# A change to a kernel

A Trainium2 kernel in raw Bass. Each change is traced through the code before it is run; then its result is given, and at the end why.

## The inputs

The reference program's inputs, by name, type and shape:

~~~text
x: float32 [4, 256, 256]
ctx_512: float32 [4, 256, 64]
L0_xattn_W0: float32 [8, 64, 32]
L0_xattn_a_self0: float32 [8, 32]
L0_xattn_a_neigh0: float32 [8, 32]
L0_xattn_b0: float32 [8, 32]
L0_xattn_W1: float32 [8, 256, 32]
L0_xattn_a_self1: float32 [8, 32]
L0_xattn_a_neigh1: float32 [8, 32]
L0_xattn_b1: float32 [8, 32]
L0_ffn_gate_w: float32 [16, 256]
L0_ffn_w_gate: float32 [16, 256, 176]
L0_ffn_w_up: float32 [16, 256, 176]
L0_ffn_w_down: float32 [16, 176, 256]
L0_ffn_sw_gate: float32 [256, 352]
L0_ffn_sw_up: float32 [256, 352]
L0_ffn_sw_down: float32 [352, 256]
L1_xattn_Wq: float32 [2048, 256]
L1_xattn_w_kc_q: float32 [16, 128, 192]
L1_xattn_w_kc_kv: float32 [16, 128, 64]
L1_xattn_W_qr: float32 [16, 192, 64]
L1_xattn_W_kr: float32 [16, 64, 64]
L1_xattn_Wo: float32 [256, 2048]
L1_ffn_w13: float32 [1408, 256]
L1_ffn_w2: float32 [256, 704]
L1_ffn_norm_w: float32 [704]
~~~

## The kernel

This version passes the check below. Parts that the changes do not touch are left out, as marked.

~~~python
from contextlib import ExitStack
import numpy as np
import concourse.bass as bass
from concourse import mybir
F32 = mybir.dt.float32
F16 = mybir.dt.float16
BF16 = mybir.dt.bfloat16
U32 = mybir.dt.uint32
ALU = mybir.AluOpType
ACT = mybir.ActivationFunctionType
AX_X = mybir.AxisListType.X
P = 128
B, S, D = 4, 256, 256
T = B * S
NT = T // P
TB = S // P
KT = D // P
CD = 64
# ... lines 19 to 21 left out
AH, AK, AQ, AR = 16, 128, 192, 64
HID = 704
# ... lines 24 to 45 left out
def build(nc, a, out):
    ctx = ExitStack()
    with ctx:
# ... lines 49 to 52 left out
        bank = [ctx.enter_context(nc.psum_tensor(f"bank{i}", [P, 512], F32)) for i in range(8)]
        X = sb("X", [P, NT, D])
        ident = sb("ident", [P, P])
        identh = sb("identh", [P, P], BF16)
# ... lines 57 to 62 left out
        xln = sb("xln", [P, TB, D])
        Nw = sb("Nw", [P, KT, AH * CD])
        Pw = sb("Pw", [P, AH // 2, D])
# ... lines 66 to 166 left out
        kvr = sb("kvr", [P, NT, 2, CD])
        w13f = arena[:, 0:KT * 2 * HID].rearrange("p (k n) -> p k n", k=KT)
        w2f = arena[:, 2816:2816 + 6 * D].rearrange("p (k n) -> p k n", k=6)
        before = place[0]
        disp = at([NT, E, CAP], dt=F16)
        place[0] = before
        w13p = at([3, KT, 2 * HID], dt=BF16)
        w2p = at([3, 6, D], dt=BF16)
# ... lines 175 to 178 left out
        qT = work[:, spare:spare + 2048].rearrange("p (j s) -> p j s", j=AH // 2)
        E2 = work[:, spare + 2048:spare + 4096].rearrange("p (f t h s) -> p f t h s", f=2, t=TB, h=2)
        ET2 = arena[:, 12288:14336].rearrange("p (f h t s) -> p f h t s", f=2, h=2, t=TB)
        cxT = arena[:, 14336:16384].rearrange("p (j s) -> p j s", j=AH // 2)
        xT3 = arena[:, 16384:16896].rearrange("p (k s) -> p k s", k=KT)
        kvb = sb("kvb", [P, TB, CD])
# ... lines 185 to 188 left out
        def piece(shape, dt=F32):
            n = int(np.prod(shape)) // (1 if dt is F32 else 2)
            lo = spot[0]
            spot[0] += n
            assert spot[0] <= 4352 or lo >= 4352 + HID and spot[0] <= 8192
            x = arena[:, lo:spot[0]]
            x = x if dt is F32 else x.bitcast(dt)
            names = "abcd"[:len(shape)]
            return x.rearrange(f"p ({' '.join(names)}) -> p {' '.join(names)}", **dict(zip(names[1:], shape[1:])))
        r1 = piece([HID])
        r2 = piece([HID])
        gated = piece([HID])
        tmp2 = piece([HID])
        tmp1 = piece([D])
        q1 = piece([2, D], BF16)
        q1T = piece([2, KT * P], BF16)
        q2T = piece([2, 6 * P], BF16)
# ... lines 206 to 211 stand in the diff
        fstat = sb("fstat", [P, B, 6])
        fveps = sb("fveps", [P, B, TB])
        fnow = sb("fnow", [P, 6])
        amax1 = sb("amax1", [P, 1])
        amax2 = sb("amax2", [P, 1])
        scl1 = sb("scl1", [P, 1])
# ... lines 218 to 221 left out
        unround = sb("unround", [P, 1])
# ... lines 223 to 239 left out
        st_out = [sem(f"st_out{g}") for g in range(2)]
        st_eout = [sem(f"st_eout{g}") for g in range(2)]
        st_z = sem("st_z")
        consts_ready = sem("consts_ready")
# ... lines 244 to 311 left out
        kvb_ready = sem("kvb_ready")
        l2_veps = sem("l2_veps")
        l2_rstd = sem("l2_rstd")
        l2_xln = sem("l2_xln")
        l2_T_mm = sem("l2_T_mm")
        l2_T_evac = sem("l2_T_evac")
        q_mm = sem("q_mm")
        q_evac = sem("q_evac")
        sc_mm = sem("sc_mm")
# ... lines 321 to 329 left out
        cx_evac = sem("cx_evac")
        o_mm = sem("o_mm")
        x3_ready = sem("x3_ready")
        wsplit_ready = sem("wsplit_ready")
        w13_part = sem("w13_part")
        f_veps = sem("f_veps")
        f_rstd = sem("f_rstd")
        f_q1 = sem("f_q1")
        f_q1T_mm = sem("f_q1T_mm")
        f_q1T = sem("f_q1T")
        f_a_mm = sem("f_a_mm")
        f_r_ready = sem("f_r_ready")
        f_g_ready = sem("f_g_ready")
        f_sq_ready = sem("f_sq_ready")
# ... lines 344 to 346 left out
        f_t2 = sem("f_t2")
        f_q2 = sem("f_q2")
        f_q2T_mm = sem("f_q2T_mm")
        f_q2T = sem("f_q2T")
        f_o_mm = sem("f_o_mm")
        f_out = sem("f_out")
        act_step = sem("act_step")
        f_relu = sem("f_relu")
        dve_step = sem("dve_step")
        pool_step = sem("pool_step")
        zero_ready = sem("zero_ready")
        big_ready = sem("big_ready")
# ... lines 359 to 364 stand in the diff
            sp.sem_inc(st_out[0], 16)
            sp.sem_inc(st_out[1], 16)
            sp.sem_inc(st_eout[0], 16)
            sp.sem_inc(st_eout[1], 16)
            rows_of = a["x"].rearrange("(t p) d -> p t d", p=P)
            def load_rows(g):
                sp.dma_start(X[:, g * TB:(g + 1) * TB, :], rows_of[:, g * TB:(g + 1) * TB, :]).then_inc(ld_x[g], 16)
            sp.dma_start(ident[:, :], a["ident"]).then_inc(ld_ident, 16)
# ... lines 373 to 413 left out
            sp.dma_start(w2f[0:HID - 5 * P, 5, :], a["w2T"][5 * P:HID, :]).then_inc(ld_w13, 16)
# ... lines 415 to 417 left out
            for e in range(E + 2):
# ... lines 419 to 421 left out
                if e >= 2:
                    sp.wait_ge(exo_ready, e - 2 + 1 + 1)
# ... lines 424 to 433 stand in the diff
            sp.wait_ge(st_eout[1], 16 * (E // 2) + 16)
            sp.wait_ge(st_z, 16)
        @block.tensor
        def _(pe):
            pe.sem_inc(q_mm, 1)
            pe.sem_inc(et2_mm, 1)
            pe.sem_inc(cx_mm, 1)
            pe.sem_inc(exd_mm, 1)
            pe.sem_inc(o_mm, 1)
            pe.sem_inc(f_q2T_mm, 1)
            pe.sem_inc(f_o_mm, 1)
# ... lines 445 to 680 left out
            for e in range(E + 2):
# ... lines 682 to 689 left out
                if 1 <= e <= E:
# ... lines 691 to 694 left out
                    for j in range(2):
                        mm = pe.transpose(bank[2 + g][0:IH, j * CAP:(j + 1) * CAP], midr[:, g, j * IH:(j + 1) * IH],
                                          ident[:, :])
                    mm.then_inc(ext_mm, 1)
                if e >= 2:
# ... lines 700 to 705 left out
                                       start=j == 0, stop=j == 1)
# ... lines 707 to 726 stand in the diff
                for h in range(2):
                    if h == 0:
                        pe.wait_ge(et2_act, b * 8 + j + 1)
                    else:
                        pe.wait_ge(et2_dve, b * 8 + j + 1)
                    for t in range(TB):
                        for m in range(TB):
                            c = m * S + t * P
                            mm = pe.transpose(bank[2 + h][:, c:c + P], E2[:, j % 2, t, h, m * P:(m + 1) * P],
# ... lines 736 to 742 stand in the diff
                            pe.wait_ge(ex2_ready, b * 32 + (4 * j + 2 * h - 1))
                        r = slice(h * CD, (h + 1) * CD)
                        mm = pe.matmul(bank[h][:, t * S:(t + 1) * S], qT[r, j, t * P:(t + 1) * P], keyT[r, b, :],
                                       start=True, stop=True, tile_position=(h * CD, 0))
# ... lines 747 to 768 stand in the diff
                pe.wait_ge(kvT_ready, 2 * b)
                for t in range(TB):
                    mm = pe.transpose(bank[6][:, t * P:(t + 1) * P],
                                      kvr[:, b * TB + t, :, :].rearrange("p a c -> p (a c)"), ident[:, :])
# ... lines 773 to 778 left out
            for c in range(2):
# ... lines 780 to 790 left out
                if c == 1:
                    pe.wait_ge(kvT_ready, 2 * B)
                    att_ln_transposes(0)
                pe.wait_ge(shm_ready, n)
                for t in range(4):
                    pe.wait_ge(shd_add, max(c * 4 + t - 1, 0))
                    for i in range(3):
                        m = min(P, IS - i * P)
                        mm = pe.matmul(bank[4 + t % 2][:, 0:D], smid[0:m, i, t * P:(t + 1) * P], swd[0:m, i, :],
# ... lines 800 to 897 stand in the diff
            act.sem_inc(q_evac, 1)
            act.sem_inc(ex2_ready, 1)
            act.sem_inc(et2_act, 1)
            act.sem_inc(f_q2, 1)
            act.sem_inc(f_q2T, 1)
# ... lines 903 to 907 left out
            def mix_taken(what, dst, src):
                act.wait_ge(mix_mm, MIX[what])
                act.activation(dst, src, ACT.Copy).then_inc(mix_evac, 1)
# ... lines 911 to 1001 left out
            for q in range(4):
# ... lines 1003 to 1005 left out
                act.activation(dst, src, ACT.Copy).then_inc(n_evac, 1)
            for n in range(0, 8, 2):
                act.wait_ge(disp_mm, n + 1)
                act.activation(xgT[:, 0, n // 2 * 512:(n // 2 + 1) * 512], bank[n % 2][:, :],
                               ACT.Copy).then_inc(disp_evac, 1)
                act.wait_ge(disp_mm, n + 2)
                act.activation(xgT[:, 1, n // 2 * 512:(n // 2 + 1) * 512], bank[1][:, :],
                               ACT.Copy).then_inc(disp_evac, 1)
            for e in range(E + 2):
# ... lines 1015 to 1019 left out
                if e >= 2:
                    act.wait_ge(exd_mm, e - 1 + 1)
                    act.wait_ge(st_eout[e % 2], (e - 2) // 2 * 16 + 16)
# ... lines 1023 to 1036 stand in the diff
                act.activation(ET2[:, j % 2, 0, :, :].rearrange("p t s -> p (t s)"), bank[2][:, :],
                               ACT.Copy).then_inc(et2_act, 1)
            def att_exp(b, j, first=False):
                if not first:
                    act.wait_ge(et2_mm, b * 16 + (2 * j - 2) + 1)
                    act.wait_ge(ri2_ready, b * 8 + j)
                for h in range(2):
                    act.wait_ge(mx_ready, b * 16 + (2 * j + h + 1))
                    for t in range(TB):
# ... lines 1046 to 1077 stand in the diff
            for c in range(2):
                for i in range(3):
# ... lines 1080 to 1083 left out
                    if n < B:
                        act.wait_ge(kvT_mm, n + 1)
# ... lines 1086 to 1142 stand in the diff
            dve.sem_inc(et2_dve, 1)
            dve.sem_inc(exm_ready, 1)
            dve.sem_inc(cx_evac, 1)
            dve.sem_inc(f_g_ready, 1)
            dve.sem_inc(f_out, 1)
            dve.sem_inc(ri2_ready, 1)
            steps = [0]
            def link(ins, base=0, alone=False):
                steps[0] += 1
                ins.then_inc(dve_step, 1)
                count = base + steps[0]
                if alone:
                    count = dve.to_reg(count)
                    dve.wait_ge(consts_ready, 1)
                dve.wait_ge(dve_step, count)
            def row(b, t):
                return X[:, bass.ds(b * TB + t, 1), :].rearrange("p o d -> p (o d)")
            def layernorm_stats(b, base, veps_sem, keep_at=None):
                stats, var = (mv[:, :, :], veps[:, :]) if keep_at is None else (
                    fstat[:, keep_at, 0:4].rearrange("p (t c) -> p t c", t=TB), fveps[:, keep_at, :])
                for t in range(TB):
                    link(dve.bn_stats(bnst[:, t, :], row(b, t)), base, not isinstance(b, int))
                link(dve.bn_aggr(stats[:, 0, :], bnst[:, 0, :]), base, not isinstance(b, int))
                link(dve.bn_aggr(stats[:, 1, :], bnst[:, 1, :]), base)
                dve.tensor_scalar(var, stats[:, :, 1], LN_EPS, None, ALU.add).then_inc(veps_sem, 1)
# ... lines 1168 to 1372 left out
            def att_ln_apply(b):
                dve.wait_ge(l2_rstd, b + 1)
                for t in range(TB):
                    dve.tensor_scalar(xln[:, t, :], row(b, t), mv[:, t, 0:1], rstd[:, t:t + 1], ALU.subtract,
                                      ALU.mult).then_inc(l2_xln, 1)
# ... lines 1378 to 1389 left out
            for c in range(2):
                for i in range(3):
# ... lines 1392 to 1394 left out
                    dve.tensor_tensor(smid[0:rows, i, :], sgs[0:rows, :], bank[2 + n % 2][0:rows, :],
                                      ALU.mult).then_inc(shm_ready, 1)
# ... lines 1397 to 1402 left out
                for t in range(4):
                    dve.wait_ge(shd_mm, c * 4 + t + 1)
                    dve.tensor_tensor(X[:, c * 4 + t, :], X[:, c * 4 + t, :], bank[4 + t % 2][:, 0:D],
                                      ALU.add).then_inc(shd_add, 1)
# ... lines 1407 to 1409 left out
                if c == 0:
                    dve.wait_ge(shd_add, 4)
                    layernorm_stats(0, base, l2_veps)
# ... lines 1413 to 1419 stand in the diff
                dve.tensor_copy(ET2[:, j % 2, 1, :, :].rearrange("p t s -> p (t s)"),
                                bank[3][:, :]).then_inc(et2_dve, 1)
            def att_max(b, j, first=False):
                if not first:
                    dve.wait_ge(ex2_ready, b * 32 + (4 * j - 4) + 1)
                for h in range(2):
                    dve.wait_ge(sc_mm, b * 16 + (2 * j + h + 1))
                    dve.tensor_reduce(nmx[:, j % 2, h, :], bank[h][:, :].rearrange("p (t s) -> p t s", t=TB),
                                      AX_X, ALU.max, negate=True).then_inc(mx_ready, 1)
# ... lines 1429 to 1435 stand in the diff
                    dve.wait_ge(en2_ready, b * 32 + (4 * j - 4) + 1)
# ... lines 1437 to 1476 stand in the diff
                link(dve.reciprocal(scl2[:, :], is2[:, g:g + 1]), base)
# ... lines 1478 to 1575 stand in the diff
            pool.wait_ge(consts_ready, 1)
            def root(count, veps_sem, rstd_sem, src=None, dst=None):
                pool.wait_ge(veps_sem, count)
                src = veps[:, :] if src is None else src
                dst = rstd[:, :] if dst is None else dst
                pool.tensor_tensor(dst, src, half[:, 0:src.shape[1]], ALU.pow).then_inc(rstd_sem, 1)
            def outer_rows(k):
# ... lines 1583 to 1586 left out
                for odd in range(2):
                    pool.tensor_scalar(selfs[:, k % 2, odd, :], parts[:, :], pickrow[:, 2 + 2 * odd:3 + 2 * odd],
                                       pickrow[:, 3 + 2 * odd:4 + 2 * odd], ALU.mult, ALU.add).then_inc(outer_ready, 1)
                pool.tensor_scalar(neighs[:, k % 2, :], parts[:, :], pickrow[:, 7:8], pickrow[:, 6:7], ALU.mult,
                                   ALU.add).then_inc(outer_ready, 1)
# ... lines 1592 to 1597 left out
            def elu(k):
# ... lines 1599 to 1604 left out
                if k >= B:
                    pool.wait_ge(h_ready, k + 1)
                    xb = X[:, (k - B) * TB:(k - B + 1) * TB, :]
# ... lines 1608 to 1657 left out
            for t in range(NT):
                if t == 6:
                    root(1, l2_veps, l2_rstd)
                for k in range(TOPK):
                    pool.indirect_dma_start(out=gath[:, t * TOPK + k, :], out_offset=None, in_=eout[:, :],
                                            in_offset=bass.IndirectOffsetOnAxis(ap=idx[:, t, k:k + 1], axis=0),
                                            ).then_inc(g_ld[t], 16)
            def normalise(b, j):
                pool.wait_ge(ri2_ready, b * 8 + (j + 1) + 1)
                for t in range(TB):
                    for h in range(2):
                        pool.tensor_scalar(E2[:, j % 2, t, h, :], E2[:, j % 2, t, h, :],
                                           R2[:, j % 2, h, t:t + 1], 1.0, ALU.mult,
# ... lines 1671 to 1706 stand in the diff
    pos = np.arange(S, dtype=np.float32)
    inv = (np.float32(1.0) / np.float32(10000.0) ** (np.arange(0, CD, 2, dtype=np.float32) / np.float32(CD)))
# ... lines 1709 to 1756 left out
~~~

## The check

Each version is built for the chip and then run in the instruction-level simulator with its race detector on. The run must end, and the outputs must be finite and agree with the reference within bounds. A version can fail by a data race, a semaphore race, a deadlock, NaN or inf, wrong values, a read of memory that it has not written, or a refusal by the build. The simulator fills memory that was never written with NaN and refuses most reads of bytes that still belong to an earlier tile.

## Change 1, to the kernel above

~~~diff
--- before.py
+++ after.py
@@ -206,6 +206,7 @@
         spot[0] = 4352 + HID
         q2 = piece([2, HID], BF16)
         yt = piece([2, D])
+        xf = piece([D])
         weighed = piece([HID])
         is1 = sb("is1", [P, 2])
         is2 = sb("is2", [P, 2])
@@ -359,6 +360,15 @@
         ld_gu = [sem(f"ld_gu{i}") for i in range(NW)]
         ld_dn = [sem(f"ld_dn{i}") for i in range(NW)]
         g_ld = [sem(f"g_ld{i}") for i in range(8)]
+        CHUNKS = ((0, 256), (256, 256), (512, HID - 512))
+        def in_bank(n, c):
+            return bank[6] if n < NT - 2 else bank[(3 * (n - NT + 2) + c) % 5]
+        def query_bank(b, i):
+            return bank[5 if b else 6 + i % 2]
+        def side_bank(n):
+            return bank[7 if n < NT - 2 else 6 if n == NT - 2 else 5]
+        def ff_steps(s):
+            return [(s - 8 - 4 * n, n) for n in range(NT - 2) if 2 <= s - 8 - 4 * n <= 9]
         block = ctx.enter_context(nc.Block())
         @block.sync
         def _(sp):
@@ -424,10 +434,9 @@
                     sp.dma_start(eout[(e - 2) * CAP:(e - 1) * CAP, :], eoS[:, e % 2, :]).then_inc(st_eout[e % 2], 16)
                     if e - 2 + NW < E:
                         load_down(e - 2 + NW)
-            with sp.Fori(0, B) as b:
-                for t in range(TB):
-                    sp.wait_ge(f_out, b * TB + (t + 1) + 1)
-                    sp.dma_start(out[bass.ds(b * S + t * P, P), :], yt[:, t, :]).then_inc(st_out[t], 16)
+            for n in range(NT):
+                sp.wait_ge(f_out, n + 1 + 1)
+                sp.dma_start(out[n * P:(n + 1) * P, :], yt[:, n % TB, :]).then_inc(st_out[n % TB], 16)
             sp.wait_ge(st_out[0], 16 * B + 16)
             sp.wait_ge(st_out[1], 16 * B + 16)
             sp.wait_ge(st_eout[0], 16 * (E // 2) + 16)
@@ -707,20 +716,20 @@
                     mm.then_inc(exd_mm, 1)
             def att_ln_transposes(b):
                 pe.wait_ge(l2_xln, b * 2 + 2)
-                pe.wait_ge(q_evac, b * 8 + 1)
+                pe.wait_ge(q_evac, b * 4 + 1)
+                pe.wait_ge(x3_ready, max(b, 1))
                 for k in range(KT):
                     for t in range(TB):
                         c = k * S + t * P
-                        mm = pe.transpose(bank[6][:, c:c + P], xln[:, t, k * P:(k + 1) * P], ident[:, :])
+                        mm = pe.transpose(bank[5 if b else 6][:, c:c + P], xln[:, t, k * P:(k + 1) * P], ident[:, :])
                 mm.then_inc(l2_T_mm, 1)
-            def att_queries(b, j, first=False):
+            def att_queries(b, i):
                 pe.wait_ge(l2_T_evac, b + 1)
-                pe.wait_ge(q_evac, b * 8 + max(j, 1))
-                if j % 2 == 1 and not first:
-                    pe.wait_ge(x3_ready, b)
-                for k in range(KT):
-                    mm = pe.matmul(bank[6 + j % 2][:, 0:S], Nw[:, k, j * P:(j + 1) * P], xT3[:, k, :],
-                                   start=k == 0, stop=k == 1)
+                pe.wait_ge(q_evac, b * 4 + i + 1 if b else max(i, 1))
+                for j in (2 * i, 2 * i + 1):
+                    for k in range(KT):
+                        mm = pe.matmul(query_bank(b, i)[:, j % 2 * S:(j % 2 + 1) * S], Nw[:, k, j * P:(j + 1) * P],
+                                       xT3[:, k, :], start=k == 0, stop=k == 1)
                 mm.then_inc(q_mm, 1)
             def att_back_transposes(b, j):
                 pe.wait_ge(en2_ready, b * 32 + (4 * j + 4) + 1)
@@ -736,7 +745,7 @@
                                               ident[:, :])
                     mm.then_inc(et2_mm, 1)
             def att_scores(b, j, first=False):
-                pe.wait_ge(q_evac, b * 8 + (j + 1) + 1)
+                pe.wait_ge(q_evac, b * 4 + j // 2 + 2)
                 for t in range(TB):
                     for h in range(2):
                         if t == 0 and not first:
@@ -747,22 +756,22 @@
                         if t == TB - 1:
                             mm.then_inc(sc_mm, 1)
             def att_context(b, j):
-                pe.wait_ge(cx_evac, b * 8 + max(j, 1))
+                pe.wait_ge(cx_evac, b * 8 + j + 1)
                 pe.wait_ge(kvb_ready, b + 1)
                 pe.wait_ge(et2_act, b * 8 + (j + 1) + 1)
                 pe.wait_ge(et2_dve, b * 8 + (j + 1) + 1)
                 for h in range(2):
                     for m in range(TB):
-                        mm = pe.matmul(bank[4 + j % 2][h * CD:(h + 1) * CD, 0:S], kvb[:, m, :],
+                        mm = pe.matmul(bank[4][h * CD:(h + 1) * CD, 0:S], kvb[:, m, :],
                                        ET2[:, j % 2, h, m, :], start=m == 0, stop=m == 1,
                                        tile_position=(0, h * CD))
                 mm.then_inc(cx_mm, 1)
             def att_output(b, last=False):
                 pe.wait_ge(cx_evac, b * 8 + 8 + 1)
-                pe.wait_ge(q_evac, b * 8 + (8 if last else 16) + 1)
+                pe.wait_ge(q_evac, b * 4 + (4 if last else 8) + 1)
                 for t in range(TB):
                     for j in range(AH // 2):
-                        mm = pe.matmul(bank[7][:, t * D:(t + 1) * D], cxT[:, j, t * P:(t + 1) * P], Pw[:, j, :],
+                        mm = pe.matmul(bank[5][:, t * D:(t + 1) * D], cxT[:, j, t * P:(t + 1) * P], Pw[:, j, :],
                                        start=j == 0, stop=j == AH // 2 - 1)
                 mm.then_inc(o_mm, 1)
             def kv_transposes(b):
@@ -800,98 +809,94 @@
                                        start=i == 0, stop=i == 2)
                     mm.then_inc(shd_mm, 1)
                     if c == 1:
-                        att_queries(0, 2 * t, first=True)
-                        att_queries(0, 2 * t + 1, first=True)
+                        att_queries(0, t)
             pe.wait_ge(shd_add, NT)
-            trs = bank[6][:, :].bitcast(BF16)
-            def ff_in_transposes(n, g, first=False):
+            def ff_in_transposes(n):
                 pe.wait_ge(f_q1, n + 1)
-                if not first:
-                    pe.wait_ge(f_q1T, n)
-                    pe.wait_ge(f_q2T, n - 1)
+                pe.wait_ge(f_q1T, n)
+                if n < NT - 2:
+                    pe.wait_ge(f_out, max(n, 1))
+                if n == NT - 2:
+                    pe.wait_ge(f_g_ready, 3 * (NT - 2))
+                if n == NT - 1:
+                    pe.wait_ge(x3_ready, B + 1)
+                trs = side_bank(n)[:, :].bitcast(BF16)
                 for k in range(KT):
-                    mm = pe.transpose(trs[:, k * P:(k + 1) * P], q1[:, g, k * P:(k + 1) * P], identh[:, :])
+                    mm = pe.transpose(trs[:, k * P:(k + 1) * P], q1[:, n % TB, k * P:(k + 1) * P], identh[:, :])
                 mm.then_inc(f_q1T_mm, 1)
-            def ff_in(n, g):
+            def ff_in(n, c):
+                lo, w = CHUNKS[c]
                 pe.wait_ge(f_q1T, n + 1)
-                pe.wait_ge(f_g_ready, max(n, 1) if isinstance(n, int) else n)
-                for u in range(2):
-                    for lo, w, bk, c in ((0, 512, u, 0), (512, HID - 512, 2, u * (HID - 512))):
-                        i = 0
-                        for part in range(3):
-                            for k in range(KT):
-                                mm = pe.matmul(bank[3 * g + bk][:, c:c + w], q1T[:, g, k * P:(k + 1) * P],
-                                               w13p[:, part, k, u * HID + lo:u * HID + lo + w],
-                                               start=i == 0, stop=i == 5)
-                                i += 1
+                if n < NT - 2 and n + c > 0:
+                    pe.wait_ge(f_g_ready, 3 * n + c)
+                if n >= NT - 2 and c == 0:
+                    pe.wait_ge(x3_ready, B + 1)
+                if n == NT - 1 and c == 2:
+                    pe.wait_ge(f_g_ready, 3 * n - 2)
+                i = 0
+                for part in range(3):
+                    for k in range(KT):
+                        both = w13p[:, part, k, :].rearrange("p (u n) -> p u n", u=2)
+                        mm = pe.matmul(in_bank(n, c)[:, 0:2 * w].rearrange("p (u n) -> p u n", u=2),
+                                       q1T[:, n % TB, k * P:(k + 1) * P], both[:, :, lo:lo + w],
+                                       start=i == 0, stop=i == 5)
+                        i += 1
                 mm.then_inc(f_a_mm, 1)
-            def ff_back_transposes(n, g):
+            def ff_back_transposes(n):
                 pe.wait_ge(f_q2, n + 1 + 1)
-                pe.wait_ge(f_q1T, min(n + 3, NT) if isinstance(n, int) else n + 3)
+                pe.wait_ge(f_q2T, n + 1)
+                pe.wait_ge(f_out, n + 1 if n < NT - 2 else NT - 1)
+                pe.wait_ge(f_q1T, n + 2 if n < NT - 3 else n + 1)
+                trs = side_bank(n)[:, :].bitcast(BF16)
                 for k in range(6):
                     m = min(P, HID - k * P)
-                    mm = pe.transpose(trs[0:m, k * P:(k + 1) * P], q2[:, g, k * P:k * P + m], identh[:, :])
+                    mm = pe.transpose(trs[0:m, (k + 2) * P:(k + 3) * P], q2[:, n % TB, k * P:k * P + m], identh[:, :])
                 mm.then_inc(f_q2T_mm, 1)
-            def ff_out(n, g):
+            def ff_out(n):
                 pe.wait_ge(f_q2T, n + 1 + 1)
-                pe.wait_ge(f_out, n + 1)
                 for k in range(6):
                     m = min(P, HID - k * P)
                     for part in range(3):
-                        mm = pe.matmul(bank[7][:, 0:D], q2T[0:m, g, k * P:(k + 1) * P], w2p[0:m, part, k, :],
-                                       start=k == 0 and part == 0, stop=k == 5 and part == 2)
+                        mm = pe.matmul(side_bank(n)[:, D:2 * D], q2T[0:m, n % TB, k * P:(k + 1) * P],
+                                       w2p[0:m, part, k, :], start=k == 0 and part == 0, stop=k == 5 and part == 2)
                 mm.then_inc(f_o_mm, 1)
             att_scores(0, 0, first=True)
             att_scores(0, 1)
-            for b in range(B - 1):
-                for j in range(2, AH // 2):
-                    att_back_transposes(b, j - 2)
-                    att_scores(b, j)
-                    att_context(b, j - 2)
-                    if j == 3:
-                        att_ln_transposes(b + 1)
-                    if j >= 4:
-                        att_queries(b + 1, 2 * j - 8)
-                        att_queries(b + 1, 2 * j - 7)
-                for j in range(2):
-                    att_back_transposes(b, j + 6)
-                    att_scores(b + 1, j)
-                    att_context(b, j + 6)
-                att_output(b)
-            for j in range(2, AH // 2 + 2):
-                att_back_transposes(B - 1, j - 2)
-                if j < AH // 2:
-                    att_scores(B - 1, j)
-                att_context(B - 1, j - 2)
-                if j == 5:
-                    ff_in_transposes(0, 0, first=True)
-                if j == 7:
-                    pe.wait_ge(f_q1T, 1)
-                    ff_in_transposes(1, 1, first=True)
             pe.wait_ge(wsplit_ready, 1)
             pe.wait_ge(w13_part, 3)
-            ff_in(0, 0)
-            att_output(B - 1, last=True)
-            ff_in(1, 1)
-            ff_in_transposes(2, 0)
-            ff_back_transposes(0, 0)
-            ff_in(2, 0)
-            ff_in_transposes(3, 1)
-            pe.wait_ge(x3_ready, B + 1)
-            ff_out(0, 0)
-            with pe.Fori(1, B - 1) as b:
-                for t in range(TB):
-                    ff_back_transposes(b * TB + (t - 1), 1 - t)
-                    ff_in(b * TB + (t + 1), 1 - t)
-                    ff_out(b * TB + (t - 1), 1 - t)
-                    ff_in_transposes(b * TB + (t + 2), t)
-            ff_back_transposes(NT - 3, 1)
-            ff_in(NT - 1, 1)
-            ff_out(NT - 3, 1)
-            ff_back_transposes(NT - 2, 0)
-            ff_out(NT - 2, 0)
-            ff_back_transposes(NT - 1, 1)
-            ff_out(NT - 1, 1)
+            for s in range(2, B * 8 + 2):
+                b, j = divmod(s, 8)
+                att_back_transposes((s - 2) // 8, (s - 2) % 8)
+                if b < B:
+                    att_scores(b, j)
+                for i, n in ff_steps(s):
+                    if i == 3:
+                        ff_in_transposes(n)
+                    elif i == 8:
+                        ff_back_transposes(n)
+                    elif i == 9:
+                        ff_out(n)
+                att_context((s - 2) // 8, (s - 2) % 8)
+                if j == 3 and b < B - 1:
+                    att_ln_transposes(b + 1)
+                if j >= 4 and b < B - 1:
+                    att_queries(b + 1, j - 4)
+                if j == 1 and b > 0:
+                    att_output(b - 1, last=b == B)
+                for i, n in ff_steps(s):
+                    if 3 <= i <= 5:
+                        ff_in(n, i - 3)
+            ff_back_transposes(NT - 3)
+            ff_out(NT - 3)
+            ff_in_transposes(NT - 2)
+            for c in range(3):
+                ff_in(NT - 2, c)
+            ff_in_transposes(NT - 1)
+            for c in range(3):
+                ff_in(NT - 1, c)
+            for n in (NT - 2, NT - 1):
+                ff_back_transposes(n)
+                ff_out(n)
         @block.scalar
         def _(act):
             act.sem_inc(exo_ready, 1)
@@ -1023,14 +1028,15 @@
                     act.activation(eoS[:, e % 2, :], bank[4 + e % 2][:, 0:D], ACT.Copy).then_inc(exo_ready, 1)
             def att_ln_evac(b):
                 act.wait_ge(l2_T_mm, b + 1)
-                act.wait_ge(q_mm, b * 8 + 1)
-                act.activation(xT3[:, :, :].rearrange("p k s -> p (k s)"), bank[6][:, :],
+                act.wait_ge(q_mm, b * 4 + 1)
+                act.activation(xT3[:, :, :].rearrange("p k s -> p (k s)"), bank[5 if b else 6][:, :],
                                ACT.Copy).then_inc(l2_T_evac, 1)
-            def att_query_evac(b, j, first=False):
-                act.wait_ge(q_mm, b * 8 + (j + 1) + 1)
-                if not first:
-                    act.wait_ge(sc_mm, b * 16 + (2 * j + 2 - 16))
-                act.activation(qT[:, j, :], bank[6 + j % 2][:, 0:S], ACT.Copy).then_inc(q_evac, 1)
+            def att_query_evac(b, i):
+                act.wait_ge(q_mm, b * 4 + i + 1 + 1)
+                if b > 0:
+                    act.wait_ge(sc_mm, b * 16 + (4 * i + 4 - 16))
+                act.activation(qT[:, 2 * i:2 * i + 2, :].rearrange("p j s -> p (j s)"), query_bank(b, i)[:, :],
+                               ACT.Copy).then_inc(q_evac, 1)
             def att_back_evac(b, j):
                 act.wait_ge(et2_mm, b * 16 + (2 * j + 1) + 1)
                 act.wait_ge(cx_mm, b * 8 + max(j, 1))
@@ -1046,32 +1052,37 @@
                         act.activation(E2[:, j % 2, t, h, :], bank[h][:, t * S:(t + 1) * S], ACT.Exp,
                                        bias=nmx[:, j % 2, h, t:t + 1],
                                        accum_out=S2[:, j % 2, h, t:t + 1]).then_inc(ex2_ready, 1)
-            trs = bank[6][:, :].bitcast(BF16)
-            def ff_in_evac(n, g, first=False):
+            def ff_in_evac(n):
                 act.wait_ge(f_q1T_mm, n + 1)
-                if not first:
-                    act.wait_ge(f_a_mm, n - 1)
-                act.activation(q1T[:, g, :], trs[:, 0:KT * P], ACT.Copy).then_inc(f_q1T, 1)
-            def ff_relu(n, g, first=False):
-                if not first:
+                if n >= 2:
+                    act.wait_ge(f_a_mm, 3 * (n - 1))
+                trs = side_bank(n)[:, :].bitcast(BF16)
+                act.activation(q1T[:, n % TB, :], trs[:, 0:KT * P], ACT.Copy).then_inc(f_q1T, 1)
+            def ff_relu(n, c):
+                lo, w = CHUNKS[c]
+                if n > 0:
                     act.wait_ge(f_sq_ready, n)
-                act.wait_ge(f_a_mm, n + 1)
-                act.wait_ge(f_g_ready, n + 1)
-                for lo, w, bk in ((0, 512, 0), (512, HID - 512, 2)):
-                    act.activation(r1[:, lo:lo + w], bank[3 * g + bk][:, 0:w], ACT.Relu,
-                                   scale=is1[:, g:g + 1]).then_inc(f_relu, 1)
-                act.wait_ge(f_relu, n * 2 + 2)
-                act.activation(r2[:, :], r1[:, :], ACT.Square).then_inc(f_r_ready, 1)
+                    act.wait_ge(f_g_ready, 3 * (n - 1) + c + 1)
+                act.wait_ge(f_a_mm, 3 * n + c + 1)
+                act.activation(r1[:, lo:lo + w], in_bank(n, c)[:, 0:w], ACT.Relu,
+                               scale=is1[:, n % TB:n % TB + 1]).then_inc(f_relu, 1)
+                act.wait_ge(f_relu, 3 * n + c + 1)
+                act.activation(r2[:, lo:lo + w], r1[:, lo:lo + w], ACT.Square).then_inc(f_r_ready, 1)
             def ff_square(n):
-                act.wait_ge(f_g_ready, n + 1 + 1)
+                act.wait_ge(f_g_ready, 3 * n + 3)
                 act.activation(r1[:, :], gated[:, :], ACT.Square, accum_out=ms[:, :]).then_inc(f_sq_ready, 1)
-            def ff_integers(n, g):
+            def ff_integers(n):
                 act.wait_ge(f_t2, n + 1)
-                act.activation(q2[:, g, :], tmp2[:, :], ACT.Identity, bias=unround[:, :]).then_inc(f_q2, 1)
-            def ff_back_evac(n, g):
+                if n >= 2:
+                    act.wait_ge(f_q2T_mm, n)
+                act.activation(q2[:, n % TB, :], tmp2[:, :], ACT.Identity, bias=unround[:, :]).then_inc(f_q2, 1)
+            def ff_back_evac(n):
                 act.wait_ge(f_q2T_mm, n + 1 + 1)
-                act.activation(q2T[:, g, 0:5 * P], trs[:, 0:5 * P], ACT.Copy).then_inc(act_step, 1)
-                act.activation(q2T[0:HID - 5 * P, g, 5 * P:6 * P], trs[0:HID - 5 * P, 5 * P:6 * P],
+                if n >= 2:
+                    act.wait_ge(f_o_mm, n)
+                trs = side_bank(n)[:, :].bitcast(BF16)
+                act.activation(q2T[:, n % TB, 0:5 * P], trs[:, 2 * P:7 * P], ACT.Copy).then_inc(act_step, 1)
+                act.activation(q2T[0:HID - 5 * P, n % TB, 5 * P:6 * P], trs[0:HID - 5 * P, 7 * P:8 * P],
                                ACT.Copy).then_inc(f_q2T, 1)
             act.wait_ge(zero_ready, 2)
             n = 0
@@ -1086,57 +1097,44 @@
                         act.activation(keyT[:, n, :], bank[6][:, 0:S], ACT.Copy).then_inc(kvT_ready, 2)
                     n += 1
             att_ln_evac(0)
-            for j in range(AH // 2):
-                att_query_evac(0, j, first=True)
+            for i in range(AH // 4):
+                att_query_evac(0, i)
             att_exp(0, 0, first=True)
             att_exp(0, 1, first=True)
             act.wait_ge(combined, 1)
-            for b in range(B - 1):
-                for j in range(2, AH // 2):
-                    att_back_evac(b, j - 2)
+            for s in range(2, B * 8 + 2):
+                b, j = divmod(s, 8)
+                for i, n in ff_steps(s):
+                    if 4 <= i <= 6:
+                        ff_relu(n, i - 4)
+                    elif i == 8:
+                        ff_integers(n)
+                att_back_evac((s - 2) // 8, (s - 2) % 8)
+                if b < B:
                     att_exp(b, j)
-                    if j == 3:
-                        att_ln_evac(b + 1)
-                    if j >= 4:
-                        att_query_evac(b + 1, 2 * j - 8)
-                        att_query_evac(b + 1, 2 * j - 7)
-                for j in range(2):
-                    att_back_evac(b, j + 6)
-                    att_exp(b + 1, j)
-            for j in range(2, AH // 2 + 2):
-                att_back_evac(B - 1, j - 2)
-                if j < AH // 2:
-                    att_exp(B - 1, j)
-                if j == 5:
-                    ff_in_evac(0, 0, first=True)
-                if j == 7:
-                    ff_in_evac(1, 1, first=True)
-            ff_relu(0, 0, first=True)
-            ff_square(0)
-            ff_relu(1, 1)
-            ff_in_evac(2, 0)
-            ff_integers(0, 0)
-            ff_square(1)
-            ff_back_evac(0, 0)
-            ff_relu(2, 0)
-            ff_in_evac(3, 1)
-            ff_integers(1, 1)
-            with act.Fori(1, B - 1) as b:
-                for t in range(TB):
-                    n = b * TB + t
-                    ff_square(n)
-                    ff_back_evac(b * TB + (t - 1), 1 - t)
-                    ff_relu(b * TB + (t + 1), 1 - t)
-                    ff_in_evac(b * TB + (t + 2), t)
-                    ff_integers(n, t)
-            ff_square(NT - 2)
-            ff_back_evac(NT - 3, 1)
-            ff_relu(NT - 1, 1)
-            ff_integers(NT - 2, 0)
-            ff_square(NT - 1)
-            ff_back_evac(NT - 2, 0)
-            ff_integers(NT - 1, 1)
-            ff_back_evac(NT - 1, 1)
+                for i, n in ff_steps(s):
+                    if i == 3:
+                        ff_in_evac(n)
+                    elif i == 6:
+                        ff_square(n)
+                    elif i == 8:
+                        ff_back_evac(n)
+                if j == 3 and b < B - 1:
+                    att_ln_evac(b + 1)
+                if j >= 4 and b < B - 1:
+                    att_query_evac(b + 1, j - 4)
+            ff_relu(NT - 3, 2)
+            ff_square(NT - 3)
+            ff_integers(NT - 3)
+            ff_back_evac(NT - 3)
+            for n in (NT - 2, NT - 1):
+                ff_in_evac(n)
+                for c in range(3):
+                    ff_relu(n, c)
+                ff_square(n)
+            for n in (NT - 2, NT - 1):
+                ff_integers(n)
+                ff_back_evac(n)
         @block.vector
         def _(dve):
             dve.sem_inc(x3_ready, 1)
@@ -1413,7 +1411,7 @@
             dve.engine_nop().then_inc(wsplit_ready, 1)
             dve.engine_nop().then_inc(combined, 1)
             def att_keys(b):
-                dve.tensor_copy(kvb[:, :, :], kvr[:, bass.ds(b * TB, TB), 0, :]).then_inc(kvb_ready, 1)
+                dve.tensor_copy(kvb[:, :, :], kvr[:, b * TB:(b + 1) * TB, 0, :]).then_inc(kvb_ready, 1)
             def att_back_evac(b, j):
                 dve.wait_ge(et2_mm, b * 16 + (2 * j + 2) + 1)
                 dve.wait_ge(cx_mm, b * 8 + max(j, 1))
@@ -1429,7 +1427,7 @@
             def att_context_evac(b, j):
                 dve.wait_ge(cx_mm, b * 8 + (j + 1) + 1)
                 dve.wait_ge(o_mm, b + 1)
-                dve.tensor_copy(cxT[:, j, :], bank[4 + j % 2][:, 0:S]).then_inc(cx_evac, 1)
+                dve.tensor_copy(cxT[:, j, :], bank[4][:, 0:S]).then_inc(cx_evac, 1)
             def att_inverse(b, j, first=False):
                 dve.wait_ge(ex2_ready, b * 32 + (4 * j + 4) + 1)
                 if not first:
@@ -1437,40 +1435,39 @@
                 dve.reciprocal(R2[:, j % 2, :, :], S2[:, j % 2, :, :]).then_inc(ri2_ready, 1)
             def att_add(b):
                 dve.wait_ge(o_mm, b + 1 + 1)
-                xb = X[:, bass.ds(b * TB, TB), :].rearrange("p t d -> p (t d)")
-                dve.tensor_tensor(xb, xb, bank[7][:, :], ALU.add).then_inc(x3_ready, 1)
+                xb = X[:, b * TB:(b + 1) * TB, :].rearrange("p t d -> p (t d)")
+                dve.tensor_tensor(xb, xb, bank[5][:, :], ALU.add).then_inc(x3_ready, 1)
             def to_integers(tmp, x, scale, base):
                 link(dve.tensor_scalar(tmp, x, scale, ROUND, ALU.mult, ALU.add), base)
                 return dve.tensor_scalar(tmp, tmp, ROUND - 128.0, ROUND + 127.0, ALU.max, ALU.min)
-            def ff_first(b, t, base):
-                if t == 0:
-                    dve.wait_ge(f_rstd, b + 1)
-                    link(dve.tensor_copy(fnow[:, :], fstat[:, bass.ds(b, 1), :].rearrange("p o c -> p (o c)")), base)
-                link(dve.tensor_scalar(xln[:, t, :], row(b, t), fnow[:, 2 * t:2 * t + 1], fnow[:, 4 + t:5 + t],
+            def ff_first(n):
+                b, t = divmod(n, TB)
+                dve.wait_ge(f_rstd, b + 1)
+                link(dve.tensor_scalar(xf[:, :], row(b, t), fstat[:, b, 2 * t:2 * t + 1], fstat[:, b, 4 + t:5 + t],
                                        ALU.subtract, ALU.mult), base)
-                link(dve.tensor_reduce(amax1[:, :], xln[:, t, :], AX_X, ALU.max, apply_absolute_value=True), base)
+                link(dve.tensor_reduce(amax1[:, :], xf[:, :], AX_X, ALU.max, apply_absolute_value=True), base)
                 link(dve.tensor_scalar(is1[:, t:t + 1], amax1[:, :], 1e-5, 1.0 / 127.0, ALU.max, ALU.mult), base)
                 link(dve.reciprocal(scl1[:, :], is1[:, t:t + 1]), base)
-            def ff_first_integers(n, t, base, first=False):
-                link(to_integers(tmp1[:, :], xln[:, t, :], scl1[:, 0:1], base), base)
-                if not first:
+                link(to_integers(tmp1[:, :], xf[:, :], scl1[:, 0:1], base), base)
+                if n >= 2:
                     dve.wait_ge(f_q1T_mm, n - 1)
                 dve.tensor_scalar(q1[:, t, :], tmp1[:, :], ROUND, None, ALU.subtract).then_inc(f_q1, 1)
-            def ff_gate(n, g, base):
-                dve.wait_ge(f_r_ready, n + 1)
-                link(dve.scalar_tensor_tensor(gated[:, 0:512], bank[3 * g + 1][:, :], is1[:, g:g + 1],
-                                              r2[:, 0:512], ALU.mult, ALU.mult), base)
-                dve.scalar_tensor_tensor(gated[:, 512:HID], bank[3 * g + 2][:, HID - 512:2 * (HID - 512)],
-                                         is1[:, g:g + 1], r2[:, 512:HID], ALU.mult, ALU.mult,
-                                         ).then_inc(f_g_ready, 1)
+            def ff_gate(n, c):
+                lo, w = CHUNKS[c]
+                dve.wait_ge(f_r_ready, 3 * n + c + 1)
+                if n > 0:
+                    dve.wait_ge(f_sq_ready, n)
+                dve.scalar_tensor_tensor(gated[:, lo:lo + w], in_bank(n, c)[:, w:2 * w], is1[:, n % TB:n % TB + 1],
+                                         r2[:, lo:lo + w], ALU.mult, ALU.mult).then_inc(f_g_ready, 1)
             def ff_mean(n):
                 dve.wait_ge(f_sq_ready, n + 1)
                 dve.tensor_scalar(msq[:, :], ms[:, :], 1.0 / HID, RMS_EPS, ALU.mult, ALU.add,
                                   ).then_inc(f_ms, 1)
-            def ff_largest(n, base):
+            def ff_largest(n):
                 dve.wait_ge(f_w_ready, n + 1)
                 link(dve.tensor_reduce(amax2[:, :], weighed[:, :], AX_X, ALU.max, apply_absolute_value=True), base)
-            def ff_second(n, g, base):
+            def ff_second(n):
+                g = n % TB
                 dve.wait_ge(f_rms, n + 1)
                 link(dve.tensor_scalar(amax2[:, :], amax2[:, :], rms[:, 0:1], 1e-5, ALU.mult, ALU.max), base)
                 link(dve.tensor_scalar(is2[:, g:g + 1], amax2[:, :], 1.0 / 127.0, None, ALU.mult), base)
@@ -1478,98 +1475,64 @@
                 link(dve.tensor_scalar(scl2[:, :], scl2[:, :], rms[:, 0:1], None, ALU.mult), base)
                 dve.wait_ge(f_q2, n + 1)
                 to_integers(tmp2[:, :], weighed[:, :], scl2[:, 0:1], base).then_inc(f_t2, 1)
-            def ff_result(n, b, t):
+            def ff_result(n):
+                b, t = divmod(n, TB)
                 dve.wait_ge(f_o_mm, n + 1 + 1)
                 dve.wait_ge(st_out[t], b * 16 + 16)
-                dve.scalar_tensor_tensor(yt[:, t, :], bank[7][:, 0:D], is2[:, t:t + 1], row(b, t), ALU.mult,
+                dve.scalar_tensor_tensor(yt[:, t, :], side_bank(n)[:, D:2 * D], is2[:, t:t + 1], row(b, t), ALU.mult,
                                          ALU.add).then_inc(f_out, 1)
             att_keys(0)
             att_max(0, 0, first=True)
             att_inverse(0, 0, first=True)
             att_max(0, 1, first=True)
             att_inverse(0, 1, first=True)
-            base += steps[0]
-            ATT_STEPS = 4
-            for b in range(B - 1):
-                base2 = b * ATT_STEPS + base
-                steps[0] = 0
-                for j in range(2, AH // 2):
-                    att_back_evac(b, j - 2)
+            for s in range(2, B * 8 + 2):
+                b, j = divmod(s, 8)
+                att_back_evac((s - 2) // 8, (s - 2) % 8)
+                for i, n in ff_steps(s):
+                    if 4 <= i <= 6:
+                        ff_gate(n, i - 4)
+                    elif i == 7:
+                        ff_mean(n)
+                        ff_largest(n)
+                if b < B:
                     att_max(b, j)
-                    att_context_evac(b, j - 2)
-                    if j == 2:
-                        layernorm_stats(b + 1, base2, l2_veps)
-                    if j == 3:
-                        dve.wait_ge(l2_T_mm, b + 1)
-                        att_ln_apply(b + 1)
+                att_context_evac((s - 2) // 8, (s - 2) % 8)
+                if j == 2 and b < B - 1:
+                    layernorm_stats(b + 1, base, l2_veps)
+                if j == 3 and b < B - 1:
+                    dve.wait_ge(l2_T_mm, b + 1)
+                    att_ln_apply(b + 1)
+                if b < B:
                     att_inverse(b, j)
-                for j in range(2):
-                    att_back_evac(b, j + 6)
-                    att_max(b + 1, j)
-                    att_context_evac(b, j + 6)
-                    att_inverse(b + 1, j)
-                att_keys(b + 1)
-                att_add(b)
-                assert steps[0] == ATT_STEPS, steps[0]
-            base += (B - 1) * ATT_STEPS
-            steps[0] = 0
-            dve.wait_ge(x3_ready, B)
-            for j in range(2, AH // 2 + 2):
-                att_back_evac(B - 1, j - 2)
-                if j < AH // 2:
-                    att_max(B - 1, j)
-                att_context_evac(B - 1, j - 2)
-                if j in (2, 3, 5):
-                    b = (2, 3, 5).index(j)
-                    layernorm_stats(b, base, f_veps, keep_at=b)
-                if j < AH // 2:
-                    att_inverse(B - 1, j)
-                if j == 4:
-                    ff_first(0, 0, base)
-                    ff_first_integers(0, 0, base, first=True)
-                if j == 6:
-                    ff_first(0, 1, base)
-                    ff_first_integers(1, 1, base, first=True)
-            ff_gate(0, 0, base)
-            ff_first(1, 0, base)
-            ff_first_integers(2, 0, base)
-            ff_mean(0)
-            ff_largest(0, base)
-            ff_second(0, 0, base)
-            att_add(B - 1)
-            ff_gate(1, 1, base)
-            ff_first(1, 1, base)
-            ff_first_integers(3, 1, base)
-            ff_mean(1)
-            ff_largest(1, base)
-            ff_second(1, 1, base)
-            dve.wait_ge(x3_ready, B + 1)
-            layernorm_stats(B - 1, base, f_veps, keep_at=B - 1)
-            base += steps[0]
-            FF_STEPS = 27
-            with dve.Fori(1, B - 1) as b:
-                base3 = b * FF_STEPS + (base - FF_STEPS)
-                steps[0] = 0
-                for t in range(TB):
-                    n = b * TB + t
-                    ff_gate(n, t, base3)
-                    ff_result(b * TB + (t - 2), b - 1, t)
-                    ff_first(b + 1, t, base3)
-                    ff_first_integers(b * TB + (t + 2), t, base3)
-                    ff_mean(n)
-                    ff_largest(n, base3)
-                    ff_second(n, t, base3)
-                assert steps[0] == FF_STEPS, steps[0]
-            base += (B - 2) * FF_STEPS
-            steps[0] = 0
-            for n in range(NT - 2, NT):
-                ff_gate(n, n % 2, base)
-                ff_result(n - 2, n // 2 - 1, n % 2)
+                for i, n in ff_steps(s):
+                    if i == 2:
+                        ff_first(n)
+                    elif i == 7:
+                        ff_second(n)
+                    elif i == 9:
+                        ff_result(n)
+                if j == 1 and b > 0:
+                    if b < B:
+                        att_keys(b)
+                    att_add(b - 1)
+                    dve.wait_ge(x3_ready, b + 1)
+                    layernorm_stats(b - 1, base, f_veps, keep_at=b - 1)
+            ff_gate(NT - 3, 2)
+            ff_mean(NT - 3)
+            ff_largest(NT - 3)
+            ff_second(NT - 3)
+            ff_first(NT - 2)
+            ff_first(NT - 1)
+            ff_result(NT - 3)
+            for n in (NT - 2, NT - 1):
+                for c in range(3):
+                    ff_gate(n, c)
                 ff_mean(n)
-                ff_largest(n, base)
-                ff_second(n, n % 2, base)
-            for n in range(NT - 2, NT):
-                ff_result(n, n // 2, n % 2)
+                ff_largest(n)
+                ff_second(n)
+            for n in (NT - 2, NT - 1):
+                ff_result(n)
         @block.gpsimd
         def _(pool):
             pool.sem_inc(en2_ready, 1)
@@ -1671,36 +1634,31 @@
                                            ALU.mult).then_inc(en2_ready, 1)
             normalise(0, 0)
             normalise(0, 1)
-            for b in range(B - 1):
-                root(b + 2, l2_veps, l2_rstd)
-                for j in range(2, AH // 2):
-                    normalise(b, j)
-                for j in range(2):
-                    normalise(b + 1, j)
             def ff_root(b):
                 root(b + 1, f_veps, f_rstd, fveps[:, b, :], fstat[:, b, 4:6])
-            def ff_weigh(n, first=False):
-                held = pool.to_reg(n + 1 + 1)
-                pool.wait_ge(consts_ready, 1)
-                pool.wait_ge(f_g_ready, held)
-                if not first:
-                    held = pool.to_reg(n)
-                    pool.wait_ge(consts_ready, 1)
-                    pool.wait_ge(f_t2, held)
+            def ff_weigh(n):
+                pool.wait_ge(f_g_ready, 3 * n + 3)
+                if n > 0:
+                    pool.wait_ge(f_t2, n)
                 pool.tensor_tensor(weighed[:, :], gated[:, :], nwb[:, :], ALU.mult).then_inc(f_w_ready, 1)
+            def ff_rms(n):
                 root(n + 1, f_ms, f_rms, msq[:, :], rms[:, :])
-            for j in range(2, AH // 2):
-                if j in (2, 3, 5):
-                    ff_root((2, 3, 5).index(j))
-                normalise(B - 1, j)
-            ff_weigh(0, first=True)
-            ff_weigh(1)
+            for s in range(2, B * 8):
+                b, j = divmod(s, 8)
+                if j == 2 and b > 0:
+                    ff_root(b - 1)
+                normalise(b, j)
+                if j == 2 and b < B - 1:
+                    root(b + 2, l2_veps, l2_rstd)
+                for i, n in ff_steps(s):
+                    if i == 6:
+                        ff_weigh(n)
+                    elif i == 7:
+                        ff_rms(n)
             ff_root(B - 1)
-            with pool.Fori(1, B - 1) as b:
-                for t in range(TB):
-                    ff_weigh(b * TB + t)
-            for n in range(NT - 2, NT):
+            for n in (NT - 3, NT - 2, NT - 1):
                 ff_weigh(n)
+                ff_rms(n)
 def _layouts(inp):
     f = lambda n: np.asarray(inp[n])
     rows = lambda n: f(n).reshape(T, -1)
~~~

### Trace

1. The hunks, in order.
- A new arena piece `xf` goes between `yt` and `weighed`.
- New helpers: `CHUNKS`, `in_bank` (bank 6 for n < 6, then banks 0 to 4), `query_bank`, `side_bank` (7, 6, 5) and `ff_steps`.
- SP's output loop is unrolled over `f_out` and `st_out`.
- PE: `q_evac` and `q_mm` go to 4 per batch. Context uses only bank 4 and attention output moves to bank 5. `ff_in` runs in three chunks, and feed-forward is woven into the attention steps.
- ACT: paired query evacuation. `ff_relu` works per chunk, with new counts on `f_g_ready`, `f_r_ready` and `f_relu`.
- DVE: `ff_first` uses `xf` and `fstat` directly. `ff_gate` works per chunk with three `f_g_ready` increments per tile.
- Pool: unrolled, with `ff_weigh` and `ff_rms` split.

2. Arena. `spot[0] = 4352 + HID` is 5056. `q2` takes 704 words to 5760, `yt` 512 to 6272, `xf` 256 to 6528 and `weighed` 704 to 7232. The assert allows 8192. `ET2` starts at 12288, so there is no overlap with attention. `w13p` is placed by lines left out.

3. Queries. `q_evac` starts at 1. `att_queries(1, 0)` waits for 5, which means all four evacuations of batch 0 are done. `(1, 1)` waits for 6, so evacuation (1, 0) has left bank 5. For b = 0, i = 2 the wait is 2, so evacuation 0 has left bank 6. Scores (0, 0) wait for 2, so qT 0 and 1 are present. `att_ln_transposes(2)` waits for `x3_ready` 2, the initial 1 plus the add of batch 0, so bank 5 is free. `att_output(0)` waits for `q_evac` 9, all queries of batch 1. These counts agree.

4. Context in bank 4. `cx_evac` starts at 1. Context (b, j) waits for `b * 8 + j + 1`, which is every earlier context evacuated. One bank is enough under that wait.

5. Can the step order deadlock? Tile n does action i in step 8 + 4n + i. For tile 0: `layernorm_stats` in step 9, `ff_root(0)` at the head of Pool's step 10, `ff_first(0)` in step 10, transposes in 11, relu and gate in 12 to 14, `ff_second` in 15, integers and back transposes in 16, result in 17. `ff_back_transposes(0)` wants `f_q1T` 2, and tile 1's evacuation is in step 15. For n = 4 it wants 6, and tile 5's evacuation is in step 31, ahead of 32. The tail wants `f_out` 6 for n = 5: the initial 1 plus results 0 to 4, the last in step 33. No cycle appears here.

6. Now `f_g_ready`. The unchanged line `dve.sem_inc(f_g_ready, 1)` stands outside every hunk: the hunk before it ends at old line 1142 with `dve.sem_inc(x3_ready, 1)`, and the next starts at 1413. So the value starts at 1. After gate (n, c), number k = 3n + c, it is k + 2. The old users allowed for this: `ff_square` waited for `n + 1 + 1`, `ff_weigh` for `n + 1 + 1`.

7. Do the new waits allow for it? `ff_square` waits for `3 * n + 3`. Value 3n + 3 is reached when gate 3n + 1, chunk 1, is done. Chunk 2 writes `gated[:, 512:704]` and gives 3n + 4. `ff_weigh` has the same threshold. `ff_relu` waits for `3 * (n - 1) + c + 1`, one short of gate (n - 1, c), which reads the r2 chunk to be overwritten. `ff_in` waits for `3 * n + c`, reached at gate k - 2, while bank 6 is still to be read by gate k - 1. All four are one low.

8. Does another chain hide the shortfall at `ff_square`? Inside the loop, ACT runs `att_exp(b, j)` before `ff_square`. It waits for `mx_ready` of this step's `att_max`, which DVE issues after `ff_gate(n, 2)`. The Trainium skill's page on PSUM calls the VectorE queue strict FIFO, so for tiles 0 to 4 (square steps 14 to 30) that chain may order it.

9. Tile 5 has action 6 in step 34, outside the loop. ACT then issues `ff_relu(NT - 3, 2)`, waits for `f_relu` 18, issues the Square into r2, and then `ff_square(5)` waits for `f_g_ready` 18. Gates 0 to 16 give 1 + 17 = 18, so the wait passes before gate 17. DVE's `ff_gate(NT - 3, 2)` waits for `f_r_ready` 18, raised by the Square immediately ahead of `ff_square`. So the read of all 704 columns of `gated` and the write of columns 512 to 703 have nothing between them. `f_sq_ready` at 5 only orders the previous square before the gate. Nothing closes this one.

10. Bank 6 is exposed earlier. Chunk 0 of tile 0 is written by PE at the end of step 11, and gate (0, 0) reads `in_bank(0, 0)[:, 256:512]` on DVE in step 12. At the end of PE's step 12, `ff_in(0, 1)` waits for `f_g_ready` 1, already met by the initial increment. Are there other ties? `att_context` in PE's step 12 waits for `et2_act`, whose ACT evacuation follows relu (0, 0), so the ACT read is covered. It also waits for `et2_dve` from `att_back_evac`, which DVE issues before the gate. `cx_evac` there counts contexts of step 11. The scores' `ex2_ready` wait is for the exponentials of step 11. None of these follows gate (0, 0). Chunk 1 then writes bank 6 columns 0 to 511 against the gate's read, on all quadrants. The Trainium skill's PSUM page says a TensorE write and a VectorE read on one bank and quadrant at once collide.

11. The remaining places. `ff_in_transposes(NT - 2)` waits for `f_g_ready` 18 before taking bank 6 from gate 17, again one low. `ff_in(NT - 1, 2)` takes bank 0 after `3 * n - 2` = 19, which is gate 17, while gate 18 reads bank 0. `f_q2`, `f_q2T`, `f_o_mm` and `f_out` keep their added 1 and agree: `ff_out(0)` waits for `f_q2T` 2, and `ff_result(0)` for `f_o_mm` 2. In `ff_first`, `xf` is written before it is read, with `link` between. SP waits for `n + 2` on `f_out`, and `st_out[t]` holds back reuse of `yt`. These are sound.

12. Weighing. The new counts fit a semaphore that starts at 0, but it starts at 1. Nothing deadlocks, because every affected wait is too low rather than too high. The first unordered pair met is `ff_in(0, 1)` against `ff_gate(0, 0)` in bank 6; the `gated` pair of tile 5 follows in the tail. Wrong numbers or a NaN could result from the same fault, but the race detector should see the unordered accesses first. The forecast is a data race.

Verdict before the run: it fails with a data race (chance of passing: 4 in 100).

### Result

The version failed with a data race.

~~~text
PsumBankConflict: PSUM bank conflict (core 0): PE WRITE(bank6) and the earlier DVE READ(bank6) both use PSUM bank 6, partitions 0-31, and nothing orders them: the earlier instruction is DVE instruction #819 and engine PE is only synchronized with DVE instructions through #818.
Prior Instruction I-6474 : DVE TensorScalarPtr wait:S[f_r_ready]>=1 out=[dt.float32@arena_set+1408:[[17408, 128], [1, 256]]] in=[dt.float32@bank6_set+256:[[512, 128], [1, 256]], dt.float32@is1_set:[[2, 128], [1, 1]], dt.float32@arena_set+704:[[17408, 128], [1, 256]]] op0=AluOpType.mult reverse0=False op1=AluOpType.mult reverse1=False apply_transpose=False is_tensor_scalar_addr=False is_scalar_tensor_tensor=True is_tensor_tensor_scan=False negate_second_output=False  update:S[f_g_ready]++1
Current Instruction I-2659 :  PE Matmult wait:S[f_g_ready]>=1 out=[dt.float32@bank6_set:[[512, 128], [1, 512]]] in=[dt.bfloat16@work_set+22272:[[38400, 128], [704, 2], [1, 256]], dt.bfloat16@arena_set+6656:[[34816, 128], [1, 128]]] start_tensor_calc=True stop_tensor_calc=False tile_size=(128, 128) tile_position=(0, 0) 
~~~

## Trying a fix

Steps 6, 7 and 10 found it: PE's Matmult waiting for f_g_ready>=1 is chunk 1 of tile 0, and unsynchronized DVE instruction #819 is gate (0, 0). All new thresholds count from zero, so dropping the initial increment mends every site at once.

~~~diff
--- before.py
+++ after.py
@@ -1142,5 +1142,4 @@
             dve.sem_inc(exm_ready, 1)
             dve.sem_inc(cx_evac, 1)
-            dve.sem_inc(f_g_ready, 1)
             dve.sem_inc(f_out, 1)
             dve.sem_inc(ri2_ready, 1)
~~~

From zero, the value 3n + c means that gate (n, c - 1) is done. Bank 6, bank 0, the r2 chunks and gated are then all guarded, tile 5's tail square included. The risk is a deadlock, since each wait now needs one more gate, but every such gate stands earlier in the step order and needs nothing behind its waiter. A second fault that the first one hid, or a user of the semaphore on a left-out line, remains possible. Chance of passing: 88 in 100.

The patched version passed the check.

The run confirms that the thresholds fit a count from zero and that the patched order ends without deadlock; the patched version was not run on a chip. The deletion cures the fault and gives up no part of the change. It was one edit, so no run tested the tail sites alone. The forecast's "every such gate stands earlier in the step order" is false: `ff_gate(0, 0)` and `ff_in(0, 1)` are both in step 12.

## Why change 1 failed

The deciding rule comes from the message and the Trainium skill's PSUM page: accesses by two engines to one bank and quadrant must be ordered. That page reports `PSUM_COLLISION` and wrong read data for overlapping TensorE writes and VectorE reads, so a chip could show both whenever the two overlap (not run).

Before the change `ff_square` and `ff_weigh` waited for `n + 1 + 1`, and `ff_in` alternated bank sets through `3 * g`, so its wait for `n` needed only the gate of tile n - 2.

The trace in hindsight. Steps 6, 7 and 10 decided it, and they hold; step 10 named the exact pair. Step 9's second race also holds on paper, though no run shows it. The patched version lacks it, since 18 then needs gate 17; the other low waits in steps 7 and 11 are mended by the same deletion. Step 8 stayed open with "may order it", and the result does not settle it. Step 2 rightly left the placement of `w13p` to left-out lines. The pass leaves the step order of step 5 free of deadlock in the simulator.

To carry over. When a change rewrites the wait counts on a semaphore, look for an initial `sem_inc` outside the edited hunks, and recount the first wait of each consumer from that starting value.
